# Attention pass: placement of the node-batch pieces and of a chunk's logits within a pipeline step

A Trainium2 kernel in Tile, reviewed for correctness before it was run.

## The reference

~~~python
import numpy as np
import jax
import jax.numpy as jnp
def _softmax(x, axis=-1):
    return jax.nn.softmax(x, axis=axis)
def _gelu(x):
    return jax.nn.gelu(x, approximate=True)
def _silu(x):
    return jax.nn.silu(x)
def _sigmoid(x):
    return jax.nn.sigmoid(x)
def _layernorm(x, axis=-1, eps=1e-05):
    m = jnp.mean(x, axis=axis, keepdims=True)
    v = jnp.var(x, axis=axis, keepdims=True)
    return (x - m) / jnp.sqrt(v + eps)
def _scatter_add(tgt, idx, src, axis=0):
    return tgt.at[idx].add(src)
def _segment_sum(src, seg, n):
    return jax.ops.segment_sum(src, seg, n)
kernel_name = 'mk_gnn_preln_d1_gnn_r8_674e66'
def setup_inputs(seed: int=0):
    np.random.seed(seed)
    _w = jnp.asarray
    def _rec_inputs():
        import jax
        import jax.numpy as jnp
        _gk = jax.random.key(seed)
        x = -0.0004942 + 1 * jax.random.normal(jax.random.fold_in(_gk, 1), (6250, 128), jnp.float32)
        src = jax.random.randint(jax.random.fold_in(_gk, 2), (200000,), 0, 6250, jnp.int32)
        dst = jnp.minimum((6250 * jax.random.uniform(jax.random.fold_in(_gk, 3), (200000,)) ** 2.0).astype(jnp.int32), 49999)
        _o = jnp.argsort(dst, stable=True)
        src = src[_o]
        dst = dst[_o]
        edge_attr_4 = 0.00132558 + 1.00026 * jax.random.normal(jax.random.fold_in(_gk, 12), (200000, 4), jnp.float32)
        return (x, src, dst, edge_attr_4)
    x, src, dst, edge_attr_4 = _rec_inputs()
    def _L0_gnn_setup():
        import jax, jax.numpy as jnp
        import numpy as np
        N, E, D, H, HD, TD, ED, G = (3750, 60000, 128, 8, 16, 512, 4, 8)
        def group_norm(x, gamma, beta, num_groups=G, eps=1e-05):
            n, c = x.shape
            xr = x.reshape(n, num_groups, c // num_groups)
            mu = xr.mean(-1, keepdims=True)
            var = ((xr - mu) ** 2).mean(-1, keepdims=True)
            xn = (xr - mu) * jax.lax.rsqrt(var + eps)
            return xn.reshape(n, c) * gamma + beta
        def mesh_conv(x, src, dst, ea, w1, b1, g, bt, w2, b2):
            m = jnp.concatenate([x[dst], x[src], ea], axis=-1) @ w1 + b1
            m = jax.nn.silu(group_norm(m, g, bt))
            m = m @ w2 + b2
            n = x.shape[0]
            out = jax.ops.segment_sum(m, dst, num_segments=n)
            cnt = jax.ops.segment_sum(jnp.ones((dst.shape[0],), m.dtype), dst, num_segments=n)
            return out / jnp.clip(cnt, 1.0)[:, None]
        key = jax.random.key(seed)
        ks = jax.random.split(key, 32)
        inp = {}
        inp['x'] = jax.random.normal(ks[0], (N, D), jnp.float32)
        inp['edge_src'] = jax.random.randint(ks[1], (E,), 0, N, jnp.int32)
        inp['edge_dst'] = jax.random.randint(ks[2], (E,), 0, N, jnp.int32)
        inp['edge_attr'] = jax.random.normal(ks[3], (E, ED), jnp.float32)
        inp['t_emb'] = jax.random.normal(ks[4], (TD,), jnp.float32)
        s = 0.02
        inp['c1_w1'] = jax.random.normal(ks[5], (2 * D + ED, D)) * s
        inp['c1_b1'] = jnp.zeros((D,))
        inp['c1_g'] = jnp.ones((D,))
        inp['c1_bt'] = jnp.zeros((D,))
        inp['c1_w2'] = jax.random.normal(ks[6], (D, D)) * s
        inp['c1_b2'] = jnp.zeros((D,))
        inp['c2_w1'] = jax.random.normal(ks[7], (2 * D + ED, D)) * s
        inp['c2_b1'] = jnp.zeros((D,))
        inp['c2_g'] = jnp.ones((D,))
        inp['c2_bt'] = jnp.zeros((D,))
        inp['c2_w2'] = jax.random.normal(ks[8], (D, D)) * s
        inp['c2_b2'] = jnp.zeros((D,))
        inp['tm_w'] = jax.random.normal(ks[9], (TD, D)) * s
        inp['tm_b'] = jnp.zeros((D,))
        inp['n1_g'] = jnp.ones((D,))
        inp['n1_b'] = jnp.zeros((D,))
        inp['n2_g'] = jnp.ones((D,))
        inp['n2_b'] = jnp.zeros((D,))
        inp['qw'] = jax.random.normal(ks[10], (D, D)) * s
        inp['qb'] = jnp.zeros((D,))
        inp['kw'] = jax.random.normal(ks[11], (D, D)) * s
        inp['kb'] = jnp.zeros((D,))
        inp['vw'] = jax.random.normal(ks[12], (D, D)) * s
        inp['vb'] = jnp.zeros((D,))
        inp['ew'] = jax.random.normal(ks[13], (ED, H)) * s
        inp['eb'] = jnp.zeros((H,))
        inp['ow'] = jax.random.normal(ks[14], (D, D)) * s
        inp['ob'] = jnp.zeros((D,))
        inp['an_g'] = jnp.ones((D,))
        inp['an_b'] = jnp.zeros((D,))
        return inp
    _L0_gnn_all = _L0_gnn_setup()
    _L0_gnn_in = {k: v for k, v in _L0_gnn_all.items() if k in ('t_emb', 'c1_w1', 'c1_b1', 'c1_g', 'c1_bt', 'c1_w2', 'c1_b2', 'c2_w1', 'c2_b1', 'c2_g', 'c2_bt', 'c2_w2', 'c2_b2', 'tm_w', 'tm_b', 'n1_g', 'n1_b', 'n2_g', 'n2_b', 'qw', 'qb', 'kw', 'kb', 'vw', 'vb', 'ew', 'eb', 'ow', 'ob', 'an_g', 'an_b')}
    del _L0_gnn_all
    return {'x': x, 'src': src, 'dst': dst, 'edge_attr_4': edge_attr_4, 'L0_gnn_t_emb': _L0_gnn_in['t_emb'], 'L0_gnn_c1_w1': _L0_gnn_in['c1_w1'], 'L0_gnn_c1_b1': _L0_gnn_in['c1_b1'], 'L0_gnn_c1_g': _L0_gnn_in['c1_g'], 'L0_gnn_c1_bt': _L0_gnn_in['c1_bt'], 'L0_gnn_c1_w2': _L0_gnn_in['c1_w2'], 'L0_gnn_c1_b2': _L0_gnn_in['c1_b2'], 'L0_gnn_c2_w1': _L0_gnn_in['c2_w1'], 'L0_gnn_c2_b1': _L0_gnn_in['c2_b1'], 'L0_gnn_c2_g': _L0_gnn_in['c2_g'], 'L0_gnn_c2_bt': _L0_gnn_in['c2_bt'], 'L0_gnn_c2_w2': _L0_gnn_in['c2_w2'], 'L0_gnn_c2_b2': _L0_gnn_in['c2_b2'], 'L0_gnn_tm_w': _L0_gnn_in['tm_w'], 'L0_gnn_tm_b': _L0_gnn_in['tm_b'], 'L0_gnn_n1_g': _L0_gnn_in['n1_g'], 'L0_gnn_n1_b': _L0_gnn_in['n1_b'], 'L0_gnn_n2_g': _L0_gnn_in['n2_g'], 'L0_gnn_n2_b': _L0_gnn_in['n2_b'], 'L0_gnn_qw': _L0_gnn_in['qw'], 'L0_gnn_qb': _L0_gnn_in['qb'], 'L0_gnn_kw': _L0_gnn_in['kw'], 'L0_gnn_kb': _L0_gnn_in['kb'], 'L0_gnn_vw': _L0_gnn_in['vw'], 'L0_gnn_vb': _L0_gnn_in['vb'], 'L0_gnn_ew': _L0_gnn_in['ew'], 'L0_gnn_eb': _L0_gnn_in['eb'], 'L0_gnn_ow': _L0_gnn_in['ow'], 'L0_gnn_ob': _L0_gnn_in['ob'], 'L0_gnn_an_g': _L0_gnn_in['an_g'], 'L0_gnn_an_b': _L0_gnn_in['an_b']}
def reference(x, src, dst, edge_attr_4, L0_gnn_t_emb, L0_gnn_c1_w1, L0_gnn_c1_b1, L0_gnn_c1_g, L0_gnn_c1_bt, L0_gnn_c1_w2, L0_gnn_c1_b2, L0_gnn_c2_w1, L0_gnn_c2_b1, L0_gnn_c2_g, L0_gnn_c2_bt, L0_gnn_c2_w2, L0_gnn_c2_b2, L0_gnn_tm_w, L0_gnn_tm_b, L0_gnn_n1_g, L0_gnn_n1_b, L0_gnn_n2_g, L0_gnn_n2_b, L0_gnn_qw, L0_gnn_qb, L0_gnn_kw, L0_gnn_kb, L0_gnn_vw, L0_gnn_vb, L0_gnn_ew, L0_gnn_eb, L0_gnn_ow, L0_gnn_ob, L0_gnn_an_g, L0_gnn_an_b):
    import jax
    import jax.numpy as jnp
    def _L0_gnn_ref(x, edge_src, edge_dst, edge_attr, t_emb, c1_w1, c1_b1, c1_g, c1_bt, c1_w2, c1_b2, c2_w1, c2_b1, c2_g, c2_bt, c2_w2, c2_b2, tm_w, tm_b, n1_g, n1_b, n2_g, n2_b, qw, qb, kw, kb, vw, vb, ew, eb, ow, ob, an_g, an_b):
        import jax, jax.numpy as jnp
        import numpy as np
        N, E, D, H, HD, TD, ED, G = (3750, 60000, 128, 8, 16, 512, 4, 8)
        def group_norm(x, gamma, beta, num_groups=G, eps=1e-05):
            n, c = x.shape
            xr = x.reshape(n, num_groups, c // num_groups)
            mu = xr.mean(-1, keepdims=True)
            var = ((xr - mu) ** 2).mean(-1, keepdims=True)
            xn = (xr - mu) * jax.lax.rsqrt(var + eps)
            return xn.reshape(n, c) * gamma + beta
        def mesh_conv(x, src, dst, ea, w1, b1, g, bt, w2, b2):
            m = jnp.concatenate([x[dst], x[src], ea], axis=-1) @ w1 + b1
            m = jax.nn.silu(group_norm(m, g, bt))
            m = m @ w2 + b2
            n = x.shape[0]
            out = jax.ops.segment_sum(m, dst, num_segments=n)
            cnt = jax.ops.segment_sum(jnp.ones((dst.shape[0],), m.dtype), dst, num_segments=n)
            return out / jnp.clip(cnt, 1.0)[:, None]
        src, dst = (edge_src, edge_dst)
        n = x.shape[0]
        h = mesh_conv(x, src, dst, edge_attr, c1_w1, c1_b1, c1_g, c1_bt, c1_w2, c1_b2)
        h = jax.nn.silu(group_norm(h, n1_g, n1_b))
        h = h + (jax.nn.silu(t_emb) @ tm_w + tm_b)
        h = mesh_conv(h, src, dst, edge_attr, c2_w1, c2_b1, c2_g, c2_bt, c2_w2, c2_b2)
        h = jax.nn.silu(group_norm(h, n2_g, n2_b))
        h = h + x
        q = (h @ qw + qb).reshape(n, H, HD)
        k = (h @ kw + kb).reshape(n, H, HD)
        v = (h @ vw + vb).reshape(n, H, HD)
        scale = HD ** (-0.5)
        logits = (q[dst] * k[src]).sum(-1) * scale + (edge_attr @ ew + eb)
        amax = jax.ops.segment_max(logits, dst, num_segments=n)
        pe = jnp.exp(logits - amax[dst])
        ssum = jax.ops.segment_sum(pe, dst, num_segments=n)
        w = pe / jnp.clip(ssum[dst], 1e-06)
        o = jax.ops.segment_sum(w[:, :, None] * v[src], dst, num_segments=n)
        o = o.reshape(n, D) @ ow + ob
        o = group_norm(o, an_g, an_b)
        return h + o
    h = jnp.maximum(_layernorm(x, axis=-1), 0.0)
    x = x + _L0_gnn_ref(h, src, dst, edge_attr_4, L0_gnn_t_emb, L0_gnn_c1_w1, L0_gnn_c1_b1, L0_gnn_c1_g, L0_gnn_c1_bt, L0_gnn_c1_w2, L0_gnn_c1_b2, L0_gnn_c2_w1, L0_gnn_c2_b1, L0_gnn_c2_g, L0_gnn_c2_bt, L0_gnn_c2_w2, L0_gnn_c2_b2, L0_gnn_tm_w, L0_gnn_tm_b, L0_gnn_n1_g, L0_gnn_n1_b, L0_gnn_n2_g, L0_gnn_n2_b, L0_gnn_qw, L0_gnn_qb, L0_gnn_kw, L0_gnn_kb, L0_gnn_vw, L0_gnn_vb, L0_gnn_ew, L0_gnn_eb, L0_gnn_ow, L0_gnn_ob, L0_gnn_an_g, L0_gnn_an_b)
    return x
_drawn_inputs = setup_inputs
def setup_inputs(seed=0):
    import zlib
    import numpy as np
    out = dict(_drawn_inputs(seed))
    spreads = {'L0_gnn_c1_b1': (0.0, 0.1),
     'L0_gnn_c1_g': (1.0, 0.2),
     'L0_gnn_c1_bt': (0.0, 0.481),
     'L0_gnn_c1_b2': (0.0, 0.1),
     'L0_gnn_c2_b1': (0.0, 0.1),
     'L0_gnn_c2_g': (1.0, 0.2),
     'L0_gnn_c2_bt': (0.0, 0.303),
     'L0_gnn_c2_b2': (0.0, 0.1),
     'L0_gnn_tm_b': (0.0, 0.1),
     'L0_gnn_n1_g': (1.0, 0.2),
     'L0_gnn_n1_b': (0.0, 0.34),
     'L0_gnn_n2_g': (1.0, 0.2),
     'L0_gnn_n2_b': (0.0, 0.1),
     'L0_gnn_qb': (0.0, 0.8),
     'L0_gnn_kb': (0.0, 2.0),
     'L0_gnn_vb': (0.0, 0.1),
     'L0_gnn_eb': (0.0, 2.0),
     'L0_gnn_ob': (0.0, 0.1),
     'L0_gnn_an_g': (1.0, 0.2),
     'L0_gnn_an_b': (0.0, 0.1)}
    factors = {'edge_attr_4': 4.46, 'L0_gnn_qw': 8.0, 'L0_gnn_kw': 8.0, 'L0_gnn_ew': 8.0}
    for name, (base, spread) in spreads.items():
        noise = np.random.default_rng([zlib.crc32(name.encode()), seed]).standard_normal(out[name].shape)
        drawn = base * np.exp(spread * noise) if base else spread * noise
        out[name] = jnp.asarray(drawn.astype(out[name].dtype))
    for name, factor in factors.items():
        out[name] = (out[name] * factor).astype(out[name].dtype)
    return out
~~~

## The kernel before

This version passed the check below.

Parts that the change does not touch are left out, as marked.

~~~python
from contextlib import ExitStack
import concourse.bass as bass
import concourse.tile as tile
from concourse import mybir, bass_isa
from concourse.masks import make_identity
from concourse._compat import with_exitstack
FP = mybir.dt.float32
BF = mybir.dt.bfloat16
I32 = mybir.dt.int32
AF = mybir.ActivationFunctionType
ALU = mybir.AluOpType
AX = mybir.AxisListType
DVE = mybir.EngineType.DVE
SP = mybir.EngineType.SP
ORDERED = (DVE, SP, mybir.EngineType.Activation, mybir.EngineType.PE)
STOP = object()
PSUM = bass.MemoryType.PSUM
DRAM = bass.MemoryType.DRAM
P = 128
D = 128
H = 8
HD = 16
NT = 1
CH = NT * P
TPC = 8
EPC = TPC * P
G = 8
GC = 2
BN = 4
LG = 2
WN = 96
RN = 92
SOON = 24
TAILS = [6, 5, 4, 3]
BY_ACT = 26
KE = 5
KW = WN + KE
DB = D + H
PITCH = D + 4
VK = H * (HD + 1)
KV = 2 * D
EPS = 1e-5
BIG = 1e30
PAD_DST = 1 << 20
@with_exitstack
def kernel_body(ctx: ExitStack, tc: tile.TileContext, x, src, dst, eat, w, out):
    nc = tc.nc
    N = x.shape[0]
    EI = src.shape[1]
    NCH = -(-EI // TPC)
    EW = NCH * TPC
    NW = -(-N // P)
    FULL = N // P
    TAIL = N - FULL * P
    const = ctx.enter_context(tc.tile_pool(name="const", bufs=1))
    tab = ctx.enter_context(tc.tile_pool(name="tab", bufs=1))
    dram = ctx.enter_context(tc.tile_pool(name="dram", bufs=1, space=DRAM))
    gpc = ctx.enter_context(ExitStack())
    GB = 4
    gp_conv = gpc.enter_context(tc.tile_pool(name="gpc", bufs=GB))
    hpc = gpc.enter_context(tc.tile_pool(name="hpc", bufs=1))
    h0 = hpc.tile([P, NW, D], FP, name="h0")
# ... lines 63 to 68 left out
    ident = const.tile([P, P], FP, name="ident")
    make_identity(nc, ident)
    iota_i = hpc.tile([P, P], I32, name="iota_i")
    nc.gpsimd.iota(iota_i, pattern=[[1, P]], base=0, channel_multiplier=0)
    iota_pi = const.tile([P, 1], I32, name="iota_pi")
    nc.gpsimd.iota(iota_pi, pattern=[[1, 1]], base=0, channel_multiplier=1)
    iota_j = const.tile([P, P], FP, name="iota_j")
    iota_p = const.tile([P, 1], FP, name="iota_p")
    eps_t = const.tile([P, 1], FP, name="eps_t")
# ... lines 78 to 80 left out
    minus_p = const.tile([P, 1], FP, name="minus_p")
    nc.vector.tensor_scalar(minus_p, iota_p, -1.0, None, ALU.mult)
    src_i = const.tile([P, EW], I32, name="src_i")
    wab = {i: hpc.tile([P, 2 * D], FP, name=f"wab_{i}") for i in (1, 2)}
# ... lines 85 to 87 left out
    def centre(pool, t, n):
        mean = pool.tile([P, 2 * H], FP, name="mean")
# ... lines 90 to 95 left out
    def load_row(queue, name):
        v = w[name]
        rows[name] = (const if name in ("ob", "an_g", "an_b") else hpc).tile([P, D], FP, name=f"r_{name}")
        queue.dma_start(
            out=rows[name], in_=bass.AP(tensor=v.tensor, offset=v.offset, ap=[[0, P], [1, D]]))
    def attribute_rows(pool, i):
        t = pool.tile([5, D], FP, name="wcb")
# ... lines 103 to 105 left out
    flat = tab.tile([P, (NW + 1) * VK], FP, name="flat")
    U = flat[:, :(NW + 1) * PITCH].rearrange("p (w c) -> p w c", c=PITCH)
    T = flat.rearrange("p (w h c) -> p w h c", h=H, c=HD + 1)
    cnt = tab.tile([P, 2, NW], FP, name="cnt")
    M = tab.tile([P, NW + 1, H], FP, name="M")
    kf = tab.tile([P, 1], FP, name="kf")
    h2_d = dram.tile([NW * P, D], FP, name="h2_d")
    a_d = {i: dram.tile([(NW + 1) * P, D], FP, name=f"a_d{i}") for i in (1, 2, 3)}
    b_d = {i: dram.tile([NW * P, D], FP, name=f"b_d{i}") for i in (1, 2)}
    kv_d = dram.tile([NW * P, KV], FP, name="kv_d")
    wc_d = {i: dram.tile([KE, D], FP, name=f"wc_d{i}") for i in (1, 2)}
    web_d = dram.tile([KE, DB], FP, name="web_d")
    dwl_d = dram.tile([P, EW], FP, name="dwl_d")
    dmod_d = dram.tile([P, EW], FP, name="dmod_d")
    rel_d = dram.tile([EW, P], FP, name="rel_d")
    nbs_d = dram.tile([NCH, H, EPC], BF, name="nbs_d")
    nbe_d = dram.tile([NCH, H, EPC], BF, name="nbe_d")
    dm0 = const.tile([P, EW], BF, name="dm0")
    ef = const.tile([P, EW], BF, name="ef")
    mask = const.tile([P, 2, NCH], FP, name="mask")
    nm2 = const.tile([P, 2, NCH], FP, name="nm2")
    lo_i = const.tile([P, NCH], I32, name="lo_i")
    w0_i = const.tile([P, NCH], I32, name="w0_i")
    w0_f = const.tile([P, NCH], FP, name="w0_f")
    trips_i = const.tile([1, NCH], I32, name="trips_i")
    nout_i = const.tile([1, 1], I32, name="nout_i")
    NWD = max(0, (NW - 8) // BN * BN)
    fix_i = {i: const.tile([1, 2], I32, name=f"fix_i{i}") for i in (1, 3)}
# ... lines 134 to 153 left out
    with tc.tile_pool(name="node0", bufs=1) as np_, tc.tile_pool(name="prep", bufs=1) as pp, \
            tc.tile_pool(name="rot", bufs=3) as rt, tc.tile_pool(name="rows", bufs=2) as rp, \
            tc.tile_pool(name="ps_t", bufs=3, space=PSUM) as pst, \
            tc.tile_pool(name="ps_o", bufs=4, space=PSUM) as pso:
        A = h0
        if TAIL:
            nc.vector.memset(A[:, FULL, :], 0.0)
        d_i = pp.tile([P, EW], I32, name="d_i")
        prev_i = pp.tile([P, EW], I32, name="prev_i")
# ... lines 163 to 191 left out
        zeros = np_.tile([P, D], FP, name="zeros")
# ... lines 193 to 195 left out
        st0 = np_.tile([P, 3, NW], FP, name="st0")
        keep = {}
        for a in range(0, NW, 4):
# ... lines 199 to 204 left out
            sq = rt.tile([P, 4, D], FP, name="sq0")
# ... lines 206 to 211 left out
            tp = pst.tile([P, 4, P], FP, name="tp")
            for i in range(m):
                nc.tensor.transpose(tp[:, i, :], A[:, a + i, :], ident)
            tT = np_.tile([P, 4, P], FP, name=f"tT{a}")
            nc.scalar.copy(tT[:, :m, :], tp[:, :m, :])
            o = pso.tile([P, 4, P], FP, name="o")
            for i in range(m):
                nc.tensor.matmul(o[:, i, :], lhsT=tT[:, i, :], rhs=wab[1][:, D:], start=True, stop=True)
            b = rt.tile([P, 4, D], FP, name="b0")
# ... lines 221 to 223 left out
        d_f = pp.tile([P, EW], FP, name="d_f")
        nc.vector.tensor_copy(d_f, d_i)
        red = pp.tile([P, 2, NCH], FP, name="red")
        redm = pp.tile([P, 2, NCH], FP, name="redm")
        tmp = pp.tile([P, EW], FP, name="tmp")
        not_first = pp.tile([P, 1], FP, name="not_first")
# ... lines 230 to 237 left out
        for a, (m, tT) in keep.items():
            o = pso.tile([P, 4, P], FP, name="o")
            for i in range(m):
                nc.tensor.matmul(o[:, i, :], lhsT=tT[:, i, :], rhs=wab[1][:, :D], start=True, stop=True)
            b = rt.tile([P, 4, D], FP, name="a0")
            nc.scalar.copy(b[:, :m, :], o[:, :m, :])
            last = nc.sync.dma_start(out=by_node(a_d[1], a, m), in_=b[:, :m, :])
        low = pp.tile([P, NCH], FP, name="low")
        nc.vector.tensor_scalar(low, redm[:, 0, :], -1.0, None, ALU.mult)
        good = pp.tile([P, NCH], FP, name="good")
        nc.vector.tensor_scalar(good, redm[:, 1, :], 0.5, None, ALU.is_lt)
        rel = pp.tile([P, EW], FP, name="rel")
        main = pp.tile([P, EW], FP, name="main")
# ... lines 251 to 259 left out
        for k in range(0, EW, 4 * P):
            for _ in to_rows(rel, rel_d, 1.0, pst.tile([P, 4, P], FP, name="tp"),
                             rp.tile([P, 4, P], FP, name="sb"), k, nc.scalar):
# ... lines 263 to 266 left out
        lm_i = pp.tile([P, NCH], I32, name="lm_i")
        nc.vector.tensor_scalar(lm_i, lo_i, P - 1, None, ALU.bitwise_and)
        lm = pp.tile([P, NCH], FP, name="lm")
# ... lines 270 to 272 left out
        dm_i = pp.tile([P, EW], I32, name="dm_i")
# ... lines 274 to 278 left out
    NPK = 3
    pk = [const.tile([P, DB], FP, name=f"pk{j}") for j in range(NPK)]
    for t in pk:
        nc.vector.memset(t, 0.0)
    cols = {n: hpc.tile([P, 1], FP, name=f"k_{n}") for n in ("n1_g", "n1_b", "n2_g", "n2_b", "tm_b")}
    squares = {n: (const if n == "ow" else hpc).tile([P, D], FP, name=f"w_{n}") for n in ("c1_w2", "c2_w2", "ow")}
    qkv_t = hpc.tile([P, 3, D], FP, name="qkv_t")
# ... lines 286 to 292 left out
    def steps_of(i):
        ends, due, n = {}, {}, 0
        for m in spread(i):
            ends[n + m] = list(range(n, n + m))
            due.setdefault(n + m + (i == 3 or n < NCH - SOON), []).extend(ends[n + m])
            n += m
        waiting, todo, left = [], [], NCH
        while left:
            n = len(todo)
            waiting += due.get(n, ())
            steps = min([m for m in due if m > n], default=n + 1) - n
            k = -(-len(waiting) // steps)
            todo.append(waiting[:k])
            waiting = waiting[k:]
            left -= k
        return ends, todo
    def plan_batches(i):
        ends, todo = steps_of(i)
        out, done = [], 0
        for n, now in enumerate(todo):
            done += len(now)
            if n % 8 == (4 if i == 3 else 1) and n > (40 if i == 3 else 80) and n + 6 < NCH \
                    and (i == 3 or n + 5 in ends):
                out.append((n, max(done - 3, 0)))
        return out if NWD else []
    plans = {1: plan_batches(1), 3: plan_batches(3)}
    plans[2] = plans[1]
    at_i = {i: const.tile([1, max(len(plans[i]), 1)], I32, name=f"at_i{i}") for i in (1, 3)}
    for i in (1, 3):
        plans[i] = plan_batches(i)
    def deferred(dp, ps):
        def tiles(*names):
            return [dp.tile([P, EW], t, name=n) for n, t in names]
        i1, i2, f1, f2 = tiles(("i1", I32), ("i2", I32), ("f1", FP), ("f2", BF))
        def batches():
            later = dp.tile([1, NCH + 1], FP, name="later")
            zero = dp.tile([1, NCH], FP, name="zero")
# ... lines 330 to 335 left out
            for i in (1, 3):
                p = plans[i]
                if not p:
                    nc.vector.memset(last[i], 0.0)
                    continue
                row = dp.tile([1, NCH], FP, name="brow")
                for j, (_, k) in enumerate(p):
                    nc.vector.tensor_copy(row[:, j:j + 1], later[:, k:k + 1])
                yield
                n = len(p)
                row2 = dp.tile([1, NCH], FP, name="brow2")
                nc.vector.tensor_tensor_scan(row2[:, :n], zero[:, :n], row[:, :n], 0.0, ALU.add, ALU.min)
# ... lines 348 to 351 left out
        def to_mend():
            for i in (1, 3):
                t = dp.tile([1, 2], FP, name="mend")
                q = dp.tile([1, 1], I32, name="mend_i")
# ... lines 356 to 364 left out
        last = {i: dp.tile([1, 1], FP, name=f"last{i}") for i in (1, 3)}
        most = dp.tile([1, 1], FP, name="most")
        red = dp.tile([P, NCH], FP, name="redd")
        is_end = dp.tile([P, 2], FP, name="is_end")
        row = dp.tile([1, 4, NCH], FP, name="row")
        hi_i = dp.tile([1, NCH], I32, name="hi_i")
        def bank():
            return ps.tile([P, 4, P], FP, name="nd", tag="nd")
        def as_row(t, to):
            for k in range(0, NCH, P):
# ... lines 375 to 378 left out
                col = dp.tile([P, 1], FP, name="col")
# ... lines 380 to 386 left out
        def in_rows(t, d_):
            for c in range(0, NCH, P):
                n = min(P, NCH - c)
                for a in range(0, TPC, 4):
# ... lines 391 to 394 left out
                    sb = dp.tile([P, 4 * P], BF, name="sbd")
# ... lines 396 to 401 left out
        def weights():
# ... lines 403 to 413 left out
            web = dp.tile([5, DB], FP, name="web")
# ... lines 415 to 430 left out
        def time():
            TD = w["t_emb"].shape[0]
            KT = TD // P
            te = dp.tile([P, KT], FP, name="te")
            nc.sync.dma_start(out=te, in_=w["t_emb"].rearrange("(k p) -> p k", p=P))
            tmw = dp.tile([P, KT, D], FP, name="tmw")
# ... lines 437 to 444 left out
            teb = dp.tile([P, KE], FP, name="teb")
# ... lines 446 to 472 left out
        yield
        by_quarter(lambda a: nc.vector.tensor_tensor(f1[:, a], i2[:, a], i1[:, a], ALU.not_equal), EW)
        nc.vector.tensor_scalar(by_chunk(f1)[:, :, 0], by_chunk(f1)[:, :, 0], is_end[:, 0:1], None, ALU.max)
        nc.vector.memset(i2[:, EI - 1:], PAD_DST)
# ... lines 477 to 480 left out
        yield from in_rows(f1, nbs_d)
        by_quarter(lambda a: nc.vector.tensor_tensor(f1[:, a], i2[:, a], i1[:, a], ALU.not_equal), EW)
        nc.vector.tensor_scalar(
            by_chunk(f1)[:, :, TPC - 1], by_chunk(f1)[:, :, TPC - 1], is_end[:, 1:2], None, ALU.max)
# ... lines 485 to 490 left out
        yield
        by_quarter(lambda a: nc.vector.scalar_tensor_tensor(
            f2[:, a], f1[:, a], float(N), f2[:, a], ALU.is_lt, ALU.subtract), EW)
        yield
        nc.vector.tensor_reduce(red, by_chunk(f2), AX.X, ALU.max)
        yield
        yield from as_row(red, row[:, 0, :])
        by_quarter(lambda a: nc.vector.scalar_tensor_tensor(
            f1[:, a], f1[:, a], float(N), f1[:, a], ALU.is_lt, ALU.mult), EW)
        yield
# ... lines 501 to 518 left out
        yield
        by_quarter(lambda a: nc.vector.scalar_tensor_tensor(
            f1[:, a], f1[:, a], 1.0, f2[:, a], ALU.add, ALU.mult), EW)
        yield
# ... lines 523 to 531 left out
    WHY = "a window of the table, by the prep above"
# ... lines 533 to 536 left out
    class Numbers:
        def __init__(self, t, engine, top):
            self.t, self.engine, self.top, self.of = t, engine, top, {}
        def __getitem__(self, c):
            if c not in self.of:
                m = min(4, NCH - c)
                _, got = nc.values_load_multi_w_load_instructions(
# ... lines 544 to 549 left out
    def load_group(c, pools):
        n = min(LG, NCH - c)
        m = min(n * TPC, EI - c * TPC)
        t = pools["ohT"].tile([P, LG, EPC], FP, name="ohT")
# ... lines 554 to 559 left out
    def loads(c, pools, rows_d, ahead):
# ... lines 561 to 567 left out
        k.pk = pk[c % NPK]
        first = pools["low"][c]
        nc.sync.dma_start(out=k.pk[:RN, :D], in_=rows_d[bass.ds(first, RN), :])
        g = c + (LG if ahead == 1 else 1)
        if g % LG == 0 and g < NCH:
# ... lines 573 to 578 left out
    class Ring:
        def __init__(self, name, bufs):
            self.name, self.bufs = name, bufs
            sem = lambda n: [tc.alloc_semaphore(f"{name}_{n}"), 0]
            self.first = [sem(f"f{j}") for j in range(bufs)]
            self.rest = [sem(f"r{t}") for t in range(1, TPC - 1)]
        def mark(self, h, c, t, last):
# ... lines 586 to 590 left out
            tc.no_tile_sem_insts.add(h.ins.name)
            s = self.rest[t - 1] if t else self.first[c % self.bufs]
            if t and s[1]:
                h.wait_op(s[0], 16 * s[1], "sem-ge")
# ... lines 595 to 597 left out
    def gather(k, g, table_d, ring=None):
        behind = None
        for t in range(k.nt):
# ... lines 601 to 605 left out
            if behind is not None:
                tc.add_manual_dep(
# ... lines 608 to 612 left out
    def onehot(k, pools, iota):
        k.oh = pools["oh"].tile([P, TPC, P], FP, name="oh")
# ... lines 615 to 627 left out
    def leftovers(body, pools):
# ... lines 629 to 634 left out
        def one(c):
# ... lines 636 to 638 left out
            with tc.For_i(0, n, 1) as r:
                k = Chunk()
                k.nt = TPC
                k.ea = lp.tile([KE, EPC], FP, name="l_ea")
# ... lines 643 to 646 left out
                else:
                    k.src = lp.tile([P, TPC], I32, name="l_src")
                    nc.sync.dma_start(out=k.src, in_=src[:, at(c, TPC)])
                    nc.sync.dma_start(out=k.ea, in_=eat[:, at(c, EPC)])
                dw = lp.tile([P, TPC], FP, name="l_dw")
                nc.sync.dma_start(out=dw, in_=dwl_d[:, at(c, TPC)])
                k.dm = lp.tile([P, TPC], FP, name="l_dm")
# ... lines 654 to 666 left out
    def left_rows(k, pools, rows_d, bank):
        lp = pools["left"]
        k.rows = lp.tile([P, DB], FP, name="l_rows")
# ... lines 670 to 672 left out
        k.ohf = lp.tile([P, TPC, P], FP, name="l_ohf")
# ... lines 674 to 679 left out
    def in_order(start):
        last = {}
        for i in nc.cur_bb.bb.instructions[start:]:
            if i.engine in last:
                tc.add_manual_dep(
# ... lines 685 to 689 left out
    def pipeline(i, stage, aside=iter(())):
        start = len(nc.cur_bb.bb.instructions)
        ends, todo = steps_of(i)
        starts = {n: j for j, (n, _) in enumerate(plans[i])}
        ahead = stage.ahead
        ks, under_way, said = {}, [], {}
        def go_on(n, those):
            for g in those:
                if said.get(g) == "held" and n + 1 in ends:
                    continue
                said[g] = next(g, STOP)
                if said[g] is STOP:
                    under_way.remove(g)
        for c in range(ahead):
            ks[c] = stage.fetch(c)
            compared(ks[c])
        stage.products(ks[0])
        for n, seconds in enumerate(todo):
            if n + ahead < NCH:
                ks[n + ahead] = stage.fetch(n + ahead)
            if n + 1 < NCH and stage.soon:
                stage.products(ks[n + 1])
            run = [ks[c] for c in ends.get(n, ())]
            stage.root(run)
            early = stage.soon and n > NCH - SOON
            if early:
                ahead_of = [g for g in under_way if said.get(g) not in ("var", "root")]
                go_on(n, ahead_of)
            if n + ahead < NCH and stage.soon:
                compared(ks[n + ahead])
            first = (lambda k: lambda: stage.first(k))(ks[n]) if n < NCH else None
            stage.then = [ks[c] for c in (todo[n + 1] if n + 1 < len(todo) else ()) if c in ks]
            if stage.second(run, [ks.pop(c) for c in seconds], first) and first:
                first()
            stage.finish()
            if n + ahead < NCH and not stage.soon:
                compared(ks[n + ahead])
            if n + 1 < NCH and not stage.soon:
                stage.products(ks[n + 1])
            if n < NCH:
                stage.early(ks, n, todo[n + 1])
            if n in starts:
                for _ in aside:
                    pass
                under_way.append(stage.batch(starts[n]))
            go_on(n, [g for g in under_way if not early or g not in ahead_of])
            if n > 4:
                next(aside, None)
            if n < NCH:
                stage.reduce(ks[n])
        stage.flush()
        for g in (*under_way, aside):
            for _ in g:
                pass
        in_order(start)
    class Nodes:
        def __init__(self, pool, bank):
            self.pool, self.bank = pool, bank
        def tile(self, m, tag, **kw):
            return self.pool.tile([P, BN, D], FP, name=f"n_{tag}", tag=tag, **kw)[:, :m, :]
# ... lines 750 to 754 left out
        def turned(self, t, m, tag="x", silu=None):
            tp = self.in_bank(t, m)
            out = self.tile(m, tag)
# ... lines 758 to 762 left out
        def times(self, tT, m, rhs):
            o = self.bank()
            for j in range(m):
                nc.tensor.matmul(o[:, j, :], lhsT=tT[:, j, :], rhs=rhs, start=True, stop=True)
            return o[:, :m, :]
        def squares_of(self, A, m):
            sq = self.tile(m, "x")
# ... lines 770 to 781 left out
    def rows_of(table_d, w, m):
        at = bass.ds(w * P, m * P) if not isinstance(w, int) else slice(w * P, (w + m) * P)
        return table_d[at, :].rearrange("(w p) c -> p w c", p=P)
    def span(w, m):
        return bass.ds(w, m) if not isinstance(w, int) else slice(w, w + m)
    def conv_nodes(b, i, w, m, idle=0, last=False):
        at = span(w, m)
        c = b.pool.tile([P, 2, BN], FP, name="n_c")
# ... lines 790 to 796 left out
        st = b.tile(m, "x")
# ... lines 798 to 803 left out
        A = b.tile(m, "A")
# ... lines 805 to 807 left out
        sq = b.squares_of(A, m)
        yield "var"
        nc.vector.tensor_reduce(b.var(), sq, AX.X, ALU.add)
        yield "root"
        if i == 1 or last:
            b.inverse(A, m)
            h0T = b.in_bank(h0[:, at, :], m) if i == 2 else None
# ... lines 815 to 838 left out
        for rhs, bias, d_ in ends:
# ... lines 840 to 844 left out
            t = b.tile(m, "o")
# ... lines 846 to 856 left out
    def residuals(pool, w, m, whole, other=None):
        hx = [p.tile([P, m, D], FP, name=f"n_{n}") for p, n in ((pool, "h2"), (other or pool, "xr"))]
# ... lines 859 to 869 left out
    def attention_nodes(b, w, m, hx=None):
        at = span(w, m)
        rec = b.pool.tile([P, BN, H], FP, name="n_rec")[:, :m, :]
        nc.vector.tensor_scalar(rec, T[:, at, :, HD], 1e-6, None, ALU.max)
        nc.vector.reciprocal(rec, rec)
        st = b.tile(m, "x")
        nc.vector.tensor_tensor(
            st.rearrange("p w (h c) -> p w h c", c=HD), T[:, at, :, :HD],
            rec[:, :, :, None].to_broadcast([P, m, H, HD]), ALU.mult)
        whole = m if not isinstance(w, int) else min(m, FULL - w)
        rest = hx
        if rest is None:
# ... lines 882 to 887 left out
        A = b.tile(m, "A")
        nc.vector.tensor_tensor(A, o, rows["ob"][:, None, :].to_broadcast([P, m, D]), ALU.add)
        sq = b.squares_of(A, m)
        yield
        nc.vector.tensor_reduce(b.var(), sq, AX.X, ALU.add)
        yield "root"
        if rest is not None:
            b.with_row(A, m, "an_g", ALU.mult)
            yield "inverse"
# ... lines 897 to 909 left out
    def nodes_of(b, i, w, m, hx=None):
        return attention_nodes(b, w, m, hx) if i == 3 else conv_nodes(b, i, w, m, last=hx is not None)
    def own_root(b, var, n):
        sd = b.pool.tile([P, BN * H], FP, name="n_sd")
        nc.scalar.activation(sd[:, :n], var[:, :n], AF.Sqrt, bias=eps_t, scale=1.0 / HD)
        yield
        b.rs = b.pool.tile([P, BN * H], FP, name="n_rs")
        nc.vector.reciprocal(b.rs[:, :n], sd[:, :n])
    def with_root(b, batch):
        var = b.pool.tile([P, BN * H], FP, name="n_var")
        b.var = lambda: var
        for r in batch:
            yield r
            if r == "root":
                yield from own_root(b, var, BN * H)
    def batch_at_once(b, i, w):
        for _ in with_root(b, nodes_of(b, i, w, BN)):
            pass
    def last_nodes(i, hx=True):
        with tc.tile_pool(name="lastn", bufs=1) as lp, tc.tile_pool(name="lastp", bufs=6, space=PSUM) as ps:
            n = NW - NWD
            var, sd, rs = (lp.tile([P, n * H], FP, name=f"ln_{t}") for t in ("var", "sd", "rs"))
            nc.scalar.activation(sd[:, :1], eps_t, AF.Sqrt)
            going = []
            for a in range(0, n, 3):
                m = min(3, n - a)
                b = Nodes(lp_of(lp, a), lambda: ps.tile([P, BN, D], FP, name="ln_ps"))
                b.var = lambda v=var[:, a * H:(a + m) * H]: v
                b.rs = rs[:, a * H:(a + m) * H]
                going.append(nodes_of(b, i, NWD + a, m, hx if hx is True else hx[:, a:a + m, :]))
            while going:
                still = [(g, r) for g, r in ((g, next(g, StopIteration)) for g in going) if r is not StopIteration]
                if any(r == "root" for _, r in still):
                    nc.scalar.activation(sd, var, AF.Sqrt, bias=eps_t, scale=1.0 / HD)
                if any(r == ("inverse" if i == 3 else "root") for _, r in still):
                    nc.vector.reciprocal(rs, sd)
                going = [g for g, _ in still]
    class lp_of:
        def __init__(self, pool, a):
            self.pool, self.a = pool, a
        def tile(self, shape, dtype, name, tag=None):
            rot = {} if tag not in ("x", "o") else {"bufs": 2}
            return self.pool.tile(shape, dtype, name=f"{name}_{self.a}", tag=f"{tag or name}_{self.a}", **rot)
    def conv(i):
# ... lines 954 to 959 left out
        with ExitStack() as es:
            pool = lambda n, b, **kw: es.enter_context(tc.tile_pool(name=f"{n}{i}", bufs=b, **kw))
# ... lines 962 to 965 left out
            hs = [hp.tile([P, TPC, PITCH], FP, name=f"h{j}") for j in range(GC + 2)]
# ... lines 967 to 969 left out
            cps = ps_.tile([P, 4 * D], FP, name="cps")
# ... lines 971 to 975 left out
            nodes = Nodes(np_of(np_, "A", "o"), lambda: nd.tile([P, BN, D], FP, name="nd", tag="nd"))
            side = es.enter_context(ExitStack())
            aside = iter(())
            if i == 1:
                aside = deferred(side.enter_context(tc.tile_pool(name="dp", bufs=1)), nd)
            def over_edges(r, n):
                return r[:, None, :].to_broadcast([P, n, D])
            def hidden(k, terms):
                k.m = ps_.tile([P, TPC, D], FP, name="m", tag="m", bufs=2)
                for t in range(k.nt):
                    for j, (lhs, rhs) in enumerate(terms):
                        nc.tensor.matmul(k.m[:, t, :], lhsT=lhs[:, t * P:(t + 1) * P], rhs=rhs,
                                         start=(j == 0), stop=(j == len(terms) - 1))
            def first(k, var, j):
                n = k.nt
                k.mt = k.h[:, :n, :D]
                nc.vector.tensor_tensor(k.mt, k.m[:, :n], k.g[:, :n], ALU.add)
                sq = wk.tile([P, TPC, D], FP, name="sq")
                nc.scalar.activation(sq[:, :n], k.mt, AF.Square)
                at = j * TPC * H
                return lambda: nc.vector.tensor_reduce(
                    var[:, at:at + n * H], sq[:, :n].rearrange("p t (g c) -> p (t g) c", c=HD), AX.X, ALU.add)
            NV = GC * TPC * H
            def deviations(n, var, also=0):
                sd = vp.tile([P, NV + BN * H], FP, name="sd")
                nc.scalar.activation(sd[:, :n + also], var[:, :n + also], AF.Sqrt, bias=eps_t, scale=1.0 / HD)
                return sd
            def normed(k):
# ... lines 1004 to 1009 left out
            def summed(k):
                k.u = ps_.tile([P, 3, PITCH], FP, name="u", tag="u", bufs=2)
# ... lines 1012 to 1021 left out
            class Stage:
                ahead, soon = 2, True
                sums, late, roots, next = [], [], False, 0
                var, j, sd = None, 0, None
                def fetch(self, c):
                    k = loads(c, pools, a_d[i], self.ahead)
                    k.g = gp.tile([P, TPC, D], FP, name="g")
                    gather(k, k.g, b_d[i], ring)
                    k.h = hs[c % len(hs)]
                    return k
                def finish(self):
# ... lines 1033 to 1035 left out
                def first(self, k):
                    if self.j == 0:
                        self.var = vp.tile([P, NV + BN * H], FP, name="var")
                    k.reduce = first(k, self.var, self.j)
                    self.j += 1
                def reduce(self, k):
                    k.reduce()
                def early(self, ks, n, then):
                    for k in [ks[c] for c in sorted(ks) if c <= n and ks[c].oh is None][:1]:
                        if n == NCH - 1 or k.c <= self.next:
                            onehot(k, pools, iota)
                def root(self, run):
                    if run:
                        n = sum(k.nt for k in run) * H
                        self.sd = deviations(n, self.var, NV + BN * H - n if self.roots else 0)
                        self.j = 0
                def second(self, run, ks, first):
                    if run and ks and run[0].c <= ks[-1].c:
                        self.inverse(run)
                        run = []
                    for k in ks:
                        self.next = k.c + 1
                        if k.oh is None:
# ... lines 1059 to 1069 left out
                        self.sums.append(k)
                    self.inverse(run)
                    return True
                def inverse(self, run):
                    if run:
                        n = sum(k.nt for k in run) * H
                        nc.vector.reciprocal(rs_ps[:, :n], self.sd[:, :n])
                        for j, k in enumerate(run):
                            k.rs = rs_ps[:, j * TPC * H:(j * TPC + k.nt) * H]
                        if self.roots:
                            nodes.rs = np_.tile([P, BN * H], FP, name="n_rs")
                            nc.vector.reciprocal(nodes.rs, self.sd[:, NV:])
                        self.roots = False
                def batch(self, j):
                    w = nc.values_load(at_i[1][0:1, j:j + 1], engines=[DVE, SP], min_val=0,
                                       max_val=max(NWD - BN, 0), skip_runtime_bounds_check_because=WHY)
                    for r in conv_nodes(nodes, i, w, BN, idle=4 if j + 1 < len(plans[i]) else 0):
                        self.roots |= r == "root"
                        yield r
                def flush(self):
# ... lines 1090 to 1092 left out
                    add_late(self.sums[0])
            stage = Stage()
            nodes.var = lambda: stage.var[:, NV:]
            pipeline(i, stage, aside)
            side.close()
            pools["left"] = pool("left", 1)
            wcl = pools["left"].tile([KE, D], FP, name="wcl")
            nc.sync.dma_start(out=wcl, in_=wc_d[i])
            def left(k):
                left_rows(k, pools, a_d[i], nodes.bank)
                k.g = gp.tile([P, TPC, D], FP, name="g")
# ... lines 1104 to 1106 left out
                var = vp.tile([P, NV + BN * H], FP, name="var")
                first(k, var, 0)()
                nc.vector.reciprocal(rs_ps[:, :TPC * H], deviations(TPC * H, var)[:, :TPC * H])
                k.rs = rs_ps[:, :TPC * H]
                normed(k)
                summed(k)
                s = U[:, bass.ds(k.win, 1), :wide].rearrange("p o c -> p (o c)")
                nc.vector.tensor_tensor(s, s, k.u[:, 0, :wide], ALU.add)
            mend(1, left, pools, lambda w: batch_at_once(nodes, i, w))
        last_nodes(i)
    class np_of:
        def __init__(self, pool, *two):
            self.pool, self.two = pool, two
        def tile(self, shape, dtype, name, tag=None):
            rot = {} if tag not in self.two else {"bufs": 2}
            return self.pool.tile(shape, dtype, name=name, tag=tag or name, **rot)
    conv(1)
# ... lines 1124 to 1129 left out
    fin = ctx.enter_context(tc.tile_pool(name="fin", bufs=1))
    with ExitStack() as es:
        pool = lambda n, b, **kw: es.enter_context(tc.tile_pool(name=f"{n}a", bufs=b, **kw))
# ... lines 1133 to 1137 left out
        us = [ps_.tile([P, 512], FP, name=f"us{j}") for j in range(2)]
        AL, UP, IO = VK + H + 1, VK + 3 * H + 1, 3 * VK + 3 * H + 1
        iota_b = wk.tile([P, D], BF, name="iota_b")
# ... lines 1141 to 1145 left out
        def banks():
            return ps_.tile([P, 2, 512], FP, name="blk", tag="blk")
# ... lines 1148 to 1150 left out
        TB = 3
        WHOLE = TPC // TB
        def products(k, terms):
            k.qe = ps_.tile([P, WHOLE + 1, 512], FP, name="qe", tag="qe")
            for t in range(k.nt):
                at = t % TB * DB
                for j, (lhs, rhs) in enumerate(terms):
                    nc.tensor.matmul(k.qe[:, t // TB, at:at + DB], lhsT=lhs[:, t * P:(t + 1) * P], rhs=rhs,
                                     start=(j == 0), stop=(j == len(terms) - 1))
        def banks_of(nt):
            full, rest = divmod(nt, TB)
            return [(slice(0, full), TB)] * (full > 0) + [(slice(full, full + 1), rest)] * (rest > 0)
        def logits(k, lg):
            ebs = wk.tile([P, TPC, H], FP, name="ebs")
# ... lines 1165 to 1173 left out
            l3 = wk.tile([P, TPC, H], FP, name="l3")
# ... lines 1175 to 1177 left out
        def load_runs(run, bp):
            nb = {}
            for name, d_ in (("nbs", nbs_d), ("nbe", nbe_d)):
                nb[name] = bp.tile([G * H, EPC], BF, name=name)
                nc.sync.dma_start(
                    out=nb[name][:len(run) * H, :],
                    in_=d_[run[0]:run[-1] + 1, :, :].rearrange("c h e -> (c h) e"))
            return nb
        def maxima(run, lg, nb, bp):
            n, c0 = len(run), run[0].c
            nt = max(k.nt for k in run)
            q, m = n * H, nt * P
            fw = bp.tile([G * H, EPC], FP, name="fw")
# ... lines 1191 to 1203 left out
            wl = vp.tile([P, TPC, G, H], FP, name="wl")
            e3 = ef[:, c0 * TPC:(c0 + n) * TPC].rearrange("p (c t) -> p t c", t=TPC)
            nc.vector.tensor_tensor(lg[:, :nt, :n, :], lg[:, :nt, :n, :], rm[:, :nt, :n, :], ALU.subtract)
            pe = ps_.tile([P, TPC, G, H], FP, name="pe", tag="pe")
            nc.scalar.activation(pe[:, :nt, :n, :], lg[:, :nt, :n, :], AF.Exp)
            nc.vector.tensor_tensor(
                wl[:, :nt, :n, :], rm[:, :nt, :n, :], e3[:, :nt, :, None].to_broadcast([P, nt, n, H]), ALU.mult)
            for j, k in enumerate(run):
                k.pe, k.wl = pe[:, :k.nt, j, :], wl[:, :k.nt, j, :]
        def weighted(k):
            k.v = vp.tile([P, TPC, VK + H + 1], FP, name="v", bufs=2)
# ... lines 1215 to 1224 left out
        def merge(k, m, tt, cm, n):
            mn = wk.tile([P, n, H], FP, name="mn")
            nc.vector.tensor_tensor(mn, cm, m, ALU.max)
            d = wk.tile([P, 2, n, H], FP, name="d")
# ... lines 1229 to 1233 left out
            k.be = wk.tile([P, n, H], FP, name="be")
# ... lines 1235 to 1245 left out
        def merge_late(k):
            pres = k.u[:, VK + H:VK + H + 1]
            nm = wk.tile([P, 2], FP, name="nm")
            nc.vector.scalar_tensor_tensor(
                nm, pres.to_broadcast([P, 2]), BIG, nm2[:, :, k.c], ALU.mult, ALU.add)
            cm = wk.tile([P, 2, H], FP, name="cm")
# ... lines 1252 to 1256 left out
        def onehot_by_act(k):
            k.oh = pools["oh"].tile([P, TPC, P], FP, name="oh")
# ... lines 1259 to 1261 left out
        class Stage:
            ahead, soon = 2, False
            sums, late, nb = [], [], None
            lg, j = None, 0
# ... lines 1266 to 1269 left out
            def fetch(self, c):
                k = loads(c, pools, a_d[3], self.ahead)
                k.g = gp.tile([P, TPC, KV], FP, name="g")
# ... lines 1273 to 1276 left out
            def first(self, k):
                if self.j == 0:
                    self.lg = wk.tile([P, TPC, G, H], FP, name="lg")
# ... lines 1280 to 1283 left out
            def reduce(self, k):
                pass
            def early(self, ks, n, then):
                for c in then[:2]:
                    if c >= NCH - BY_ACT:
                        onehot_by_act(ks[c])
            def root(self, run):
                if self.nb is None and self.runs:
                    self.nb = load_runs(self.runs.pop(0), self.bp)
            def second(self, run, ks, first):
                pieces = iter(())
                if run:
                    pieces = maxima(run, self.lg, self.nb, self.bp)
                    self.nb, self.j = None, 0
                for n, k in enumerate(ks):
                    mine = pieces if n == len(ks) - 1 else iter(())
                    next(mine, None)
                    if k.oh is None:
# ... lines 1302 to 1308 left out
                        self.values(k)
                    sums(k, VK + H + 1)
                    next(mine, None)
                    self.values_ahead(ks[n + 1:] or self.then)
                    if self.sums:
                        merge_late(self.sums[0])
                        self.late.append(self.sums.pop())
                    self.sums.append(k)
                self.pieces = pieces
                return True
            def values(self, k):
                weighted(k)
                nc.scalar.copy(k.v[:, :k.nt, VK:VK + H], k.wl)
                nc.scalar.copy(k.v[:, :k.nt, VK + H], ef[:, k.c * TPC:k.c * TPC + k.nt])
            def values_ahead(self, ks):
                for k in ks[:1]:
                    if k.pe is not None and k.v is None:
                        self.values(k)
            def finish(self):
# ... lines 1328 to 1340 left out
        with tc.tile_pool(name="bpa", bufs=1) as bp, tc.tile_pool(name="ohTa", bufs=2) as pools["ohT"]:
# ... lines 1342 to 1348 left out
        webl = pools["left"].tile([KE, DB], FP, name="webl")
        nc.sync.dma_start(out=webl, in_=web_d)
        def left(k):
# ... lines 1352 to 1354 left out
            k.g = gp.tile([P, TPC, KV], FP, name="g")
            gather(k, k.g, kv_d)
            products(k, [(k.ohf.rearrange("p t e -> p (t e)"), k.rows), (k.ea, webl)])
            lg = lp.tile([P, TPC, H], FP, name="l_lg")
            logits(k, lg)
            neg = lp.tile([P, 4, P], FP, name="l_neg")
            part = lp.tile([P, H, 2], FP, name="l_part")
            junk = lp.tile([P, 4, P], FP, name="l_junk")
# ... lines 1363 to 1370 left out
            cm = lp.tile([P, H], FP, name="l_cm")
            nc.vector.tensor_reduce(cm, part, AX.X, ALU.max)
            me = ps_.tile([P, TPC, H], FP, name="l_me", tag="pe")
            for t in range(TPC):
                nc.tensor.matmul(me[:, t, :], lhsT=k.ohf[:, t, :], rhs=cm, start=True, stop=True)
            nc.vector.tensor_tensor(lg, lg, me, ALU.subtract)
            nc.vector.tensor_scalar(lg, lg, 0.0, None, ALU.min)
            k.pe = lp.tile([P, TPC, H], FP, name="l_pe")
# ... lines 1379 to 1383 left out
            add(k, tt, 1)
        mend(3, left, pools, lambda w: batch_at_once(nodes, 3, w))
    last_nodes(3, hx[0])
_WEIGHTS = ['t_emb', 'c1_w1', 'c1_b1', 'c1_g', 'c1_bt', 'c1_w2', 'c1_b2', 'c2_w1', 'c2_b1', 'c2_g',
            'c2_bt', 'c2_w2', 'c2_b2', 'tm_w', 'tm_b', 'n1_g', 'n1_b', 'n2_g', 'n2_b', 'qw', 'qb',
            'kw', 'kb', 'vw', 'vb', 'ew', 'eb', 'ow', 'ob', 'an_g', 'an_b']
def kernel(**inputs):
# ... lines 1391 to 1402 left out
    eat[4] = 1
    nc = bacc.Bacc("TRN2", target_bir_lowering=False, num_devices=1)
    arrays = {}
    def given(name, a):
        arrays[f"in_{name}_dram"] = a
        return nc.dram_tensor(f"in_{name}_dram", a.shape, mybir.dt.from_np(a.dtype), kind="ExternalInput").ap()
    args = [given("x", x), given("src", columns(src, 0)), given("dst", columns(dst, PAD_DST)), given("eat", eat)]
    w = {n: given(n, np.ascontiguousarray(inputs[f"L0_gnn_{n}"])) for n in _WEIGHTS}
    out = nc.dram_tensor("out_0_dram", x.shape, FP, kind="ExternalOutput").ap()
# ... lines 1412 to 1416 left out
~~~

## The change

In the attention pass, node-batch work and the logits of the current chunk were emitted after the whole of `second`. The change emits them inside `second`, straight after the last chunk's sums, so DVE and ACT have independent work before `values_ahead` and `merge_late`. In steps that end a run, the batch pieces stay at the end of the step, because the run's maxima need the shared PSUM tile. `second` returns False because it now calls `first` itself, and the convolution passes keep their order.

~~~diff
--- before.py
+++ after.py
@@ -711,11 +711,12 @@
                 stage.products(ks[n + 1])
             run = [ks[c] for c in ends.get(n, ())]
             stage.root(run)
             early = stage.soon and n > NCH - SOON
+            ahead_of = [g for g in under_way if said.get(g) not in ("var", "root")] if early or not (stage.soon or run) else []
             if early:
-                ahead_of = [g for g in under_way if said.get(g) not in ("var", "root")]
                 go_on(n, ahead_of)
+            stage.between = (lambda n, those: lambda: go_on(n, those))(n, ahead_of)
             if n + ahead < NCH and stage.soon:
                 compared(ks[n + ahead])
             first = (lambda k: lambda: stage.first(k))(ks[n]) if n < NCH else None
             stage.then = [ks[c] for c in (todo[n + 1] if n + 1 < len(todo) else ()) if c in ks]
@@ -731,9 +732,9 @@
             if n in starts:
                 for _ in aside:
                     pass
                 under_way.append(stage.batch(starts[n]))
-            go_on(n, [g for g in under_way if not early or g not in ahead_of])
+            go_on(n, [g for g in under_way if g not in ahead_of])
             if n > 4:
                 next(aside, None)
             if n < NCH:
                 stage.reduce(ks[n])
@@ -1294,8 +1295,14 @@
                 pieces = iter(())
                 if run:
                     pieces = maxima(run, self.lg, self.nb, self.bp)
                     self.nb, self.j = None, 0
+                def others():
+                    self.between()
+                    if first:
+                        first()
+                if not ks:
+                    others()
                 for n, k in enumerate(ks):
                     mine = pieces if n == len(ks) - 1 else iter(())
                     next(mine, None)
                     if k.oh is None:
@@ -1308,15 +1315,17 @@
                     if k.v is None:
                         self.values(k)
                     sums(k, VK + H + 1)
                     next(mine, None)
+                    if n == len(ks) - 1:
+                        others()
                     self.values_ahead(ks[n + 1:] or self.then)
                     if self.sums:
                         merge_late(self.sums[0])
                         self.late.append(self.sums.pop())
                     self.sums.append(k)
                 self.pieces = pieces
-                return True
+                return False
             def values(self, k):
                 weighted(k)
                 nc.scalar.copy(k.v[:, :k.nt, VK:VK + H], k.wl)
                 nc.scalar.copy(k.v[:, :k.nt, VK + H], ef[:, k.c * TPC:k.c * TPC + k.nt])
~~~

## The check

The check is the build for the chip, then a run in the instruction-level simulator with its race detector on. The run must end, and the outputs must be finite and agree with the reference within bounds. The ways it can end:

A. it passes
B. a data race: two accesses to the same memory (SBUF, PSUM or DRAM) that nothing orders, a PSUM bank conflict among them
C. a semaphore race: a wait that different increments can meet, or an increment or clear that is not ordered with a wait and can change what the wait sees
D. deadlock or hang: instructions wait on each other for ever, whether the build finds the cycle, the simulator stops, or the run times out
E. NaN or inf turns up in an output or on the way
F. wrong values: finite, but they differ from the reference by more than the check allows
G. a read of memory that was never written or still holds another tile's data, or an access out of bounds
H. the build refuses the kernel: no space, an operand or instruction that the hardware rules do not allow, or a check of the builder such as low-precision accumulation
I. the chip stops the program with an error

## The review, before the run

**Call counts.** `others()` runs once per step: through `if not ks`, or at `n == len(ks) - 1`. `second` returns False, so the pipeline cannot repeat `first()`. For n >= NCH `first` is None and is guarded. `go_on` takes each generator once per step, because the last call takes only `g not in ahead_of`. A batch appended in this step is not in `ahead_of`, so its first advance is still at the end. Generators that said "root" also stay at the end. The lambda binds n and the list by value.

**Convolution passes.** `stage.soon` is True, so `ahead_of` is empty unless `early`. When `early`, the list and its `go_on` are as before. `between` is set but never called there.

**PSUM banks.** The visible attention tiles are qe 3 banks, us 2, blk 2 and pe 1, which is all eight. The node bank is elided, but it almost certainly shares blk with `maxima`.
- Holding a blk tile across a run's maxima would deadlock under the order `in_order` forces. `ahead_of` is empty when `run` is non-empty, so node work in a run step still follows `finish`.
- The "held" test on `n + 1 in ends` still applies with the same n.
- A non-run step has empty `pieces`, so nothing visible in it competes for blk.
- Sharing qe is ruled out: node work used to sit between `products(n+1)` and `first(n+1)` and would already have locked.

**lg and qe.** `maxima(run, self.lg, ...)` binds the old lg at the call, and `self.j = 0` precedes `others()`. Relative to the maxima pieces, `first` keeps its place: before `finish`, and where `ks` is not empty after three `next(mine)`. `products(ks[n + 1])` still follows `first(n)`, so the single qe tile is read before it is written again.

**g slots, the doubtful place.** The gather for chunk n is emitted at step n-2. Pool is not in `ORDERED`, so it may wait for a `weighted` emitted later. `first(n)` now precedes step n's `values_ahead`, so a slot freed only there would close a cycle on DVE.
- For a run of 8 starting at a, maxima come at step a+8 and seconds begin at a+9, at least one per step.
- Chunk a gets its values by step a+9, before `others()`. Chunk a+j (j > 0) gets them by step a+8+j through `values_ahead`, a lag of 8.
- The old version needed at least 9 g buffers, because of chunk a.
- With 9, `first(n)` needs chunk n-9. If that chunk opens a run, its values come by step n, before `others()`. Otherwise they come in step n-1. Both precede `first(n)`.
- The tail runs (6, 5, 4, 3) only shorten the lag.

The elided buffer count therefore cannot separate the two versions.

**Table T.** A batch starts at the end of its planned step and covers windows closed before chunk done-3. Sums and late adds lag by about two chunks. A read in the middle of the next step still sees complete windows. Tile orders the later adds behind the read.

**Shared `nodes.var` and `nodes.rs`.** An older batch at "root" would now run after a newer one in a step. Batches start 8 steps apart and the root comes within the first several advances, so this should not occur.

**us, v, pe, wl.** `sums`, `merge_late`, `values` and `finish` keep their mutual order. `first` touches none of these tiles.

**Semaphores and loads.** Fetch order, the ring's increments and waits, and the SP loads of each chunk are unchanged. Node output DMAs only move earlier. Their inputs do not depend on work now placed after them.

**Numerics and reads.** The operations and operands are the same, and there is no new tile or shape.

**Least trust:** node segments holding blk across a yield near the short tail runs, where the elided bodies decide.

Chances: A 89%, B 1%, C 1%, D 5%, E 0.5%, F 1.5%, G 1%, H 1%, I 0%.

Forecast: A.

## The result

The version passed the check.

## An earlier try

An earlier version of this change deadlocked:

~~~text
DeadlockException: Deadlock detected!
Tile g_47777 (needed by I-47780, InstDMACopy from kernel.py::601) is waiting for a slot of tag 'g' (without tag= or offset=, a tile's tag is its name) of pool 'gpa' (bufs=11); all of that tag's slots are held by g_46589, g_46682, g_46771, g_46906, g_47036, g_47129, g_47225, g_47328, g_47466, g_47602, g_47691.
Tile blk_47386 (needed by I-47387, InstMatmult from kernel.py::754) is waiting for a slot of tag 'blk' (without tag= or offset=, a tile's tag is its name) of pool 'psa' (bufs=1); all of that tag's slots are held by blk_47377.
If the tiles on a line above must be live at the same time, raise bufs= for their tag or give some of them another tag.
  line 1421, in kernel: with tile.TileContext(nc) as tc:
~~~

From that version to this one:

~~~diff
--- before.py
+++ after.py
@@ -706,19 +706,19 @@
         stage.products(ks[0])
         for n, seconds in enumerate(todo):
             if n + ahead < NCH:
                 ks[n + ahead] = stage.fetch(n + ahead)
             if n + 1 < NCH and stage.soon:
                 stage.products(ks[n + 1])
             run = [ks[c] for c in ends.get(n, ())]
             stage.root(run)
             early = stage.soon and n > NCH - SOON
-            ahead_of = [g for g in under_way if said.get(g) not in ("var", "root")] if early or not stage.soon else []
+            ahead_of = [g for g in under_way if said.get(g) not in ("var", "root")] if early or not (stage.soon or run) else []
             if early:
                 go_on(n, ahead_of)
             stage.between = (lambda n, those: lambda: go_on(n, those))(n, ahead_of)
             if n + ahead < NCH and stage.soon:
                 compared(ks[n + ahead])
             first = (lambda k: lambda: stage.first(k))(ks[n]) if n < NCH else None
             stage.then = [ks[c] for c in (todo[n + 1] if n + 1 < len(todo) else ()) if c in ks]
             if stage.second(run, [ks.pop(c) for c in seconds], first) and first:
                 first()
~~~

## Which parts matter

Each of these was run through the same check:

- the change without its part at lines 735 to 735 (from `go_on(n, [g for g in under_way if not early or g not in ahead_of])`) of the kernel before: passed the check

## Why

**The one-slot PSUM tag `blk`.** This is the place the earlier try decides. Pool `psa` has `bufs=1`. In that try any attention step could emit batch pieces in the middle of `second`, run steps included.

In code order the holder `blk_47377` comes first. The waiter `blk_47386`, needed by a matmul at line 754 among the `Nodes` helpers, comes after it.

On a run step whose `ks` is not empty, `others()` is called after three `next(mine, None)`. At that point `maxima` has been advanced three times, and what remains of it is left to `finish`. The natural reading is that `maxima` holds `blk` across its yield and its release comes from a later piece. The node matmul was then placed before that release, and `in_order(start)` adds dependences in emission order within an engine; together with the data dependences between the engines, these kept the release from being moved ahead of it. The bodies of `maxima` and of the bank are left out, so the holder's identity is inferred.

The other tool line reads as a consequence. The eleven `g` holders include three numbered above the blocked matmul, and the waiting `g_47777` is numbered higher still. Pool's gathers ran on until no slot was left.

**The cure.** The only difference from the try to this version is `if early or not (stage.soon or run) else []`. On a run step `ahead_of` is now empty, `self.between()` does nothing, and the pieces run in the last `go_on`, after `stage.finish()`. On a step without a run `pieces = iter(())`, so `others()` falls inside no maxima, provided that `finish`, whose body is left out, used up the pieces of the run step before. Dropping `or run` brings back the deadlocked version.

**One advance per step.** The last call takes `g not in ahead_of`. A run kept the old filter, `if not early or g not in ahead_of`. In attention `early` is False, so there a batch could advance both in the middle and at the end of a non-run step. It passed. The new filter is therefore not needed to pass this check; it keeps the old pace of at most one piece per step.

A batch that finishes in the middle is removed from `under_way` before the last list is built, so it is not advanced again.

**`first` exactly once.** `others()` is reached once: through `if not ks`, or at `n == len(ks) - 1`. `return False` stops the pipeline's own `first()`. Had `return True` stayed, `first` would run twice for a chunk and `self.j`, if it counts calls as in the convolution stage, would step twice (not run).

**`lg` and `qe`.** `maxima(run, self.lg, ...)` takes the old `lg`, and `self.j = 0` follows, before `others()`. On a run step `first` still comes before `finish`, and after three advances of `maxima` where `ks` is not empty. `products(ks[n + 1])` comes after `second`, so `qe` keeps its order of `first(n)` and then the next products.

**`g`.** The tag has eleven slots. By the review's count a chunk's values come at most nine steps after its own step, so the values of the chunk eleven back have been emitted before `first(n)`.

**Not settled.** The evidence does not show which step deadlocked in the try, which elided line holds `blk`, or whether the new order is faster.

## On a chip

The pass leaves timing on silicon open, and the gain that the new order is meant to give was not measured by anything shown. The Trainium skill's page "PSUM — Partial Sum Buffer" says the chip does not arbitrate two engines on one bank and quadrant but raises `PSUM_COLLISION`; the race detector found none in the simulated order, and no chip run is shown.

## The review in hindsight

The forecast was right, and the deciding step was in its PSUM paragraph: node work that needs `blk` must not fall inside a run's maxima, and "`ahead_of` is empty when `run` is non-empty". The earlier try fails without exactly that term, with `blk` at `bufs=1` named by the tool. The guess that the node bank "almost certainly shares blk with `maxima`" fits the tool's line as well: two `blk` tiles, one of them needed by a matmul among the `Nodes` helpers.

The least-trusted place named the right tag, though nothing shown says that the try locked near the tail runs or that a node segment was the holder. D was rightly the largest chance after A.

The `g` count was sound without the buffer count, which the tool gives as 11, two above the nine that the review took as the old version's minimum. The review also listed one advance per generator and step among its closed checks. The run with the old filter shows that this is pacing and not a condition for passing, which does not change the verdict.

## What to carry to other kernels

When work is moved into the middle of another generator's steps, list the tags with one slot or few that either side holds across a yield, and check that the moved work does not take one between the other's allocation and its last use. Forced emission order can turn such an overlap into a deadlock at build time; here a condition that sends the work elsewhere on just those steps cured it. When a deadlock report names two tags, place the waiters in code order first: the later one, here the gather's `g`, may only be the queue filling up behind the earlier one.
